# A change to a kernel

A Trainium2 kernel in raw Bass. Each change is traced through the code before it is run; then its result is given, and at the end why.

## The inputs

The reference program's inputs, by name, type and shape:

~~~text
L0_attn_x: float32 [8, 512, 128]
L0_attn_Wq: float32 [128, 128]
L0_attn_bq: float32 [128]
L0_attn_Wk: float32 [128, 128]
L0_attn_bk: float32 [128]
L0_attn_Wv: float32 [128, 128]
L0_attn_bv: float32 [128]
L0_attn_Wo: float32 [128, 128]
L0_attn_bo: float32 [128]
L0_ffn_conv_w: float32 [128, 128, 3]
L0_ffn_conv_b: float32 [128]
L0_ffn_wqkv: float32 [384, 128]
L0_ffn_bqkv: float32 [384]
L0_ffn_wo: float32 [128, 128]
L0_ffn_bo: float32 [128]
L0_ffn_ln1_g: float32 [128]
L0_ffn_ln1_b: float32 [128]
L0_ffn_gate_w: float32 [128, 8]
L0_ffn_gate_b: float32 [8]
L0_ffn_w1: float32 [8, 128, 512]
L0_ffn_b1: float32 [8, 512]
L0_ffn_w2: float32 [8, 512, 128]
L0_ffn_b2: float32 [8, 128]
L0_ffn_ln2_g: float32 [128]
L0_ffn_ln2_b: float32 [128]
~~~

## The kernel

This version passes the check below. Parts that the changes do not touch are left out, as marked.

~~~python
from contextlib import ExitStack
import numpy as np
import concourse.bass as bass
from concourse import mybir
ALU = mybir.AluOpType
ACT = mybir.ActivationFunctionType
AX = mybir.AxisListType
F32 = mybir.dt.float32
F32R = mybir.dt.float32r
B, S, D = 8, 512, 128
H, DH = 16, 8
E, FF = 8, 512
TC = S // 128
FC = FF // 128
G, HG = 4, 4
SEG, DIL = 64, 4
EPS = 1e-5
SCALE = float(DH) ** -0.5
UNITS = 2 * B
Q_HI, Q_LO = (0, 1), (2,)
K_HI, K_LO = (1, 2), (0,)
RUNS = ((Q_HI, Q_LO), (K_HI, K_LO))
PAIRS = H // 2
VC = DH + 1
QUARTER = 32
PRODUCT_ROWS = 3 * DH
MAX_ROW, MAX_ROWS = 94, 4
FREE_ROW = 88
FOR_MAX = ((0, PRODUCT_ROWS), (32, 32 + PRODUCT_ROWS))
FOR_PROBS = ((64, 96), (96, 98 + PRODUCT_ROWS))
DATA_AT = ((0, 32), (64, 98))
LOAD_CHUNKS = (((0, 5), (5, PAIRS)), ((0, 4), (4, PAIRS)))
CHUNK_LOADS = 16 * 2 * 2
TICKS = 64
P2_AT = 24
PV_LAG = 5
EXPERTS_AT = 112
DOWN_LAG = 6
RING = 4
GATE_RING = 4
MID_FIRST = 6
AT = {
    "f_load": -46, "f_stats": -47.5, "f_centre": -44.5, "f_rs": -46.5, "f_norm": -40.5, "f_xT": -36.5,
    "f_xh": -37, "f_xl": -36.5, "f_conv": -28, "f_ch": -28, "f_cl": -28, "f_q": -25.5, "f_q1": -26, "f_q2": -26,
    "f_k": -23, "f_k1": -23, "f_k2": -23, "f_qs": -25, "f_ks": -22, "f_v": -6, "f_vs": -6, "ctx0": 59.5,
    "ctx1": 89, "cT": 90.5, "x1": 93.5, "x1p": 92.5, "x1T": 94.5, "c_stats": 94.5, "c_centre": 95.5, "c_rs": 95,
    "c_norm": 98.5, "xnT": 107.5, "x1h": 109, "x1l": 110.5, "gate": 112, "lg": 111.5, "eg": 112.5, "pr": 114,
    "prT": 118, "prTs": 116.5, "gate_out": 119, "gate_in": 120, "e_load": 180, "e_T": 183.5, "e_t": 183.5,
    "e_stats": 183.5, "e_centre": 183.5, "e_rs": 184.5, "e_zb": 179, "e_norm": 185.5, "e_zg": 187, "e_x": 187,
    "e_store": 187.5, "m_load": 0, "m_stats": 0.5, "m_centre": 4, "m_rs": 3, "m_norm": 4.5, "m_xT": 9,
    "m_xh": 9, "m_xl": 10, "m_q": 11.5, "m_mq": 11.5, "m_k": 14, "m_qk": 14, "m_s": 15, "m_sc": 15.5,
    "m_load2": 22, "m_ex": 19.5, "m_sum": 21.5, "m_w": 22.5, "m_v": 26, "m_o": 26, "m_out": 34, "m_t": 34,
    "m_x": 32, "m_store": 37, "nm_split": -5.5,
}
class Unit:
    def __init__(self, number, parity):
        self.n, self.parity = number, parity
    def count(self, per_unit, k):
        return per_unit * self.n + k
def wait(eng, sem, value):
    if isinstance(value, int) and value <= 0:
        return
    eng.wait_ge(sem, value)
def macaron(nc, x, Wq, bq, Wk, bk, Wv, bv, Wo, bo, conv_w, conv_b, wqkv, bqkv, wo, bo2, ln1_g, ln1_b,
            gate_w, gate_b, w1, b1, w2, b2, ln2_g, ln2_b, out):
    with ExitStack() as ctx:
        def sb(name, shape, dt=F32):
            return ctx.enter_context(nc.sbuf_tensor(name, shape, dt))
        def psum(name):
            return ctx.enter_context(nc.psum_tensor(name, [128, 512], F32))
        def sem(name):
            return ctx.enter_context(nc.semaphore(name))
        score1 = ctx.enter_context(nc.psum_tensor("score1", [128, 2, 512], F32))
        score2 = ctx.enter_context(nc.psum_tensor("score2", [128, 2, 512], F32))
        ctx_ps = psum("ctx_ps")
        hid_y = ctx.enter_context(nc.psum_tensor("hid_y", [128, 2, 512], F32))
        hid_ps, y_ps = hid_y[:, 0, :], hid_y[:, 1, :]
        misc = psum("misc")
        w1h, w1l = sb("w1h", [128, E * FF], F32R), sb("w1l", [128, E * FF], F32R)
        w2h, w2l = sb("w2h", [128, E * FC, D], F32R), sb("w2l", [128, E * FC, D], F32R)
# ... lines 81 to 86 left out
        NV = E * FC + 10 + E
        cols = sb("cols", [128, NV])
        (V_CONV, V_BQ, V_BK, V_BV, V_G1, V_B1, V_MBQ, V_MBK, V_MBV) = range(E * FC, E * FC + 9)
        V_B2, V_BO = E * FC + 9, E * FC + 9 + E
# ... lines 91 to 96 left out
        resid = sb("resid", [128, S])
        f_xn = sb("f_xn", [128, S])
# ... lines 99 to 104 left out
        V = [sb(f"V{p}", [128, TC, H // 2, 3 * VC]) for p in range(2)]
# ... lines 106 to 119 left out
        hidh, hidl = sb("hidh", [128, RING, S], F32R), sb("hidl", [128, RING, S], F32R)
        gate_b128 = sb("gate_b128", [128, GATE_RING, S])
        gated = sb("gated", [128, S])
        yacc = [sb(f"yacc{p}", [128, S]) for p in range(2)]
        zn = x1n
        m_xn = sb("m_xn", [128, S])
        mxh, mxl = xh[:, 1:S + 1], xl[:, 1:S + 1]
        mq = rest
        NSG = S // SEG
# ... lines 129 to 139 left out
        dram = [nc.dram_tensor(f"{n}_dram", [3, DH, H, S], F32).ap() for n in ("q_parts", "k_parts")]
        stream = nc.dram_tensor("stream_dram", [B, S, D], F32).ap()
        gate_dram = nc.dram_tensor("gate_dram", [E, S], F32).ap()
        s = {}
        for n in """
            ld_x ld_vec ld_small ld_conv ld_qkv ld_wo ld_mid ld_bc
            zero_v zero_ctx set_wo set_bo fills_in ident_ready held_dve held_sp consts pads_zero
            heads_ready mask_ready g2_half
            set_turned set_cols set_ch set_cl set_qh set_ql set_mh set_ml
# ... lines 149 to 151 left out
            f_xn f_xT f_xh f_xl f_conv f_c f_ch f_cl f_qk f_p1 f_p2 f_v f_vs
            a_s1 a_max a_n1 a_n2 a_nmT a_mr a_m_in a_s2 a_s2_first a_exp a_exp_first a_pv a_ctx a_rden a_norm
            c_cT c_x1 c_x1p c_x1T c_xn c_xnT c_x1h c_x1f c_x1l gate_out
            c_gate f_in e_in e_stored m_in m_in2 m_stored c_lg c_gmax c_lg2 c_eg c_gsum c_ginv c_pr c_prT c_prTs
            h_mm h_hi h_hi_cast h_full h_lo h_lo_alone y_mm y_gated y_acc
            e_T e_t e_zn e_zg e_zb e_x
            m_xn m_xT m_xh m_xl m_q m_mq m_k m_qk m_s m_max m_sc m_ex m_sum m_inv m_wt m_w m_v m_o m_out m_t
            m_x
        """.split():
            assert n not in s, n
            s[n] = sem(n)
        def col(k):
            return cols[:, k:k + 1]
        def chunk(ap, c):
            return ap[:, c * 128:(c + 1) * 128]
        def rows_of(dram, b):
            at = dram[b:b + 1] if isinstance(b, int) else dram[bass.ds(b, 1)]
            return at.rearrange("a (c p) d -> p (a c) d", p=128)
        def chunks(tile):
            return tile[:].rearrange("p (c d) -> p c d", c=TC)
        s["pack_in"] = [[sem(f"pack_in_{use}{c}") for c in range(2)] for use in ("max", "probs")]
        s["parts_out"] = [sem("q_parts_out"), sem("k_parts_out")]
        s["gate_in"] = [sem(f"gate_in{k}") for k in range(GATE_RING)]
        s["ld_w"] = [sem(f"ld_w{k}") for k in range(GATE_RING)]
        LAST_UNIT = UNITS - 1
        NM_AT = {19 + 16 * g: g for g in range(G)}
        CTX_TURN = {AT["ctx0"]: 0, AT["ctx1"]: 1}
        def misc_use(op, free, per, k, mid=False):
            at, back = AT[op] % TICKS, int(AT[op] // TICKS)
            return at, ("mid", back) if mid else back, free, per, k
        misc_uses = sorted(
            [(at % TICKS, at // TICKS, "a_mr", 4, g + 1) for at, g in NM_AT.items()]
            + [misc_use("x1", "c_x1p", 1, 1), misc_use("x1T", "c_cen", 1, 1), misc_use("xnT", "c_x1f", 1, 1), misc_use("gate", "c_lg", 1, 1),
               misc_use("prT", "c_prTs", 1, 1), misc_use("e_T", "e_t", 1, 1), misc_use("f_xT", "f_xl", 1, 1),
               misc_use("f_conv", "f_cl", 1, 1), misc_use("f_q", "f_p2", 2, 1), misc_use("f_k", "f_p2", 2, 2),
               misc_use("f_v", "f_vs", 1, 1)]
            + [misc_use(op, free, 1, 1, mid=True) for op, free in
# ... lines 189 to 191 left out
        def in_iteration(i0, back):
            if isinstance(back, tuple):
                return MID_FIRST <= i0 - back[1] < MID_FIRST + B
            return 0 <= i0 - back <= LAST_UNIT
        def wait_misc(pe, tick, i, i0):
            before = [(t, b, n, per, k, 0) for t, b, n, per, k in misc_uses if t < tick]
            earlier = [(t, b, n, per, k, 1) for t, b, n, per, k in misc_uses]
            for t, b, n, per, k, ago in reversed(earlier + before):
                if in_iteration(i0 - ago, b):
                    u = i - ago - (MID_FIRST + b[1] if isinstance(b, tuple) else b)
                    wait(pe, s[n], per * u + k)
                    return
        def run(eng, iteration):
            for i in range(-1, UNITS + 2):
                iteration(i, i % 2, i)
        def walk(i, parity, i0, unit_tick, mid_tick=None):
            for t in (h / 2 if h % 2 else h // 2 for h in range(2 * TICKS)):
                for back in (0, -1):
                    if mid_tick and in_iteration(i0, ("mid", back)):
                        mid_tick(t + TICKS * back, Unit(i - back - MID_FIRST, parity), t, i, i0)
                for back in (2, 1, 0, -1):
                    if in_iteration(i0, back):
                        unit_tick(t + TICKS * back, Unit(i - back, (parity - back) % 2), t, i, i0)
        def staged(k):
            return gate_b128[:, k % GATE_RING, :], s["ld_w"][k % GATE_RING], 16 * (k // GATE_RING + 1)
        def split_of(k):
            if k < E:
                return [w[:, k * FF:(k + 1) * FF] for w in (w1h, w1l)]
            return [w[:, (k - E) * FC:(k - E + 1) * FC, :].rearrange("p f d -> p (f d)") for w in (w2h, w2l)]
        FIRST_ALONE = (LAST_UNIT - 1) * E * FC + (2 * TICKS - EXPERTS_AT) // 2
        def alone(u, n):
            return isinstance(u.n, int) and u.n * E * FC + n >= FIRST_ALONE
        EARLY_MAX = 32 + (EXPERTS_AT - TICKS) // 2
        EARLY_EXP = 32 + (EXPERTS_AT - TICKS - P2_AT) // 2
        def banks_for_max(k):
            return hid_y if k < EARLY_MAX and k % 2 else score1
        def hid_bank(u, n):
            return score1[:, 0, :] if alone(u, n) and n % 2 else hid_ps
        def evicted_twice(u, n):
            return alone(u, n) or n % 2 == 0
        def wait_hi(eng, u, n):
            k = u.n * E * FC + n
            if alone(u, n):
                wait(eng, s["h_hi"], FIRST_ALONE // 2 + k - FIRST_ALONE + 1)
            else:
                wait(eng, s["h_hi" if evicted_twice(u, n) else "h_hi_cast"], k // 2 + 1)
        def wait_lo(eng, u, k):
            if alone(u, k - 1):
                wait(eng, s["h_lo_alone"], u.n * E * FC + k - FIRST_ALONE)
            else:
                wait(eng, s["h_lo"], u.count(32, k))
        def by_offset(ap):
            return ap.rearrange("p (n s r) -> p n r s", n=NSG, r=DIL)
        def over_steps(v):
            return v[:].unsqueeze(3).to_broadcast([128, NSG, DIL, SEG // DIL])
        def centre(eng, key, n, dst, src=None):
            mv = ln[key][1]
            wait(eng, s[f"{key}_mv"], n + 1)
            eng.tensor_tensor(chunks(dst), chunks(src or dst), mv[:, :, 0:1].to_broadcast([128, TC, D]), ALU.subtract)\
                .then_inc(s[f"{key}_cen"], 1)
        def normalise(eng, key, n, dst, done):
            rs = ln[key][2]
            wait(eng, s[f"{key}_cen"], n + 1)
            wait(eng, s[f"{key}_rs"], n + 1)
            eng.tensor_tensor(chunks(dst), chunks(dst), rs[:].unsqueeze(2).to_broadcast([128, TC, D]), ALU.mult)\
                .then_inc(s[done], 1)
        def scale_out(eng, u):
            wait(eng, s["e_zn"], u.count(1, 1))
            wait(eng, s["g2_half"], 2)
            eng.tensor_tensor(chunks(zn), chunks(zn), g2_b[:].unsqueeze(1).to_broadcast([128, TC, D]), ALU.mult)\
                .then_inc(s["e_zg"], 1)
        def add_out(eng, u):
            wait(eng, s["e_zg"], u.count(1, 1))
            wait(eng, s["e_zb"], u.count(1, 1))
            eng.tensor_tensor(resid[:], resid[:], zn[:], ALU.add).then_inc(s["e_x"], 1)
        SPLIT_EVERY = TICKS // (2 * E)
        LOADS_AT = {-19: (0, 0, 0), -16: (1, 0, 0), -7: (0, 1, 0), -6: (1, 1, 0),
# ... lines 269 to 271 left out
        def _(sp):
            def load(dst, src, name):
                sp.dma_start(dst, src).then_inc(s[name], 16)
            def row(v):
                return v.rearrange("(a n) -> a n", a=1)
# ... lines 277 to 297 left out
            load(gb_b[:], gate_b.partition_broadcast(128), "ld_bc")
            load(mwo[:], Wo, "ld_small")
            load(gws[:], gate_w, "ld_small")
            load(stream[B // 2:], x[B // 2:], "ld_x")
            sp.wait_ge(s["consts"], 4)
            ones, zeros = gated[0:MAX_ROW + MAX_ROWS - FREE_ROW, :], m_xn[0:MAX_ROW - FREE_ROW, :]
            for dst, src in ((Kp, ones), (Qp, zeros)):
                n = src.shape[0]
                sp.dma_start(dst[FREE_ROW:FREE_ROW + n].bitcast(F32), src.unsqueeze(1).to_broadcast([n, PAIRS, S]))\
                    .then_inc(s["fills_in"], 16)
            def wait_sp(sem, value):
                wait(sp, sem, value)
                sp.sem_inc(s["held_sp"], 1)
            def tick(T, u, t, i, i0):
                for k, at in ((0, AT["f_qs"]), (1, AT["f_ks"])):
                    if T == at:
                        for use in s["pack_in"]:
                            for chunk_in in use:
                                wait_sp(chunk_in, u.count(CHUNK_LOADS, 0))
                        for part, written in enumerate(("f_p1", "f_p2")):
                            wait_sp(s[written], u.count(2, k + 1))
                            for run in RUNS[k][part]:
                                sp.dma_start(dram[k][run].rearrange("d h q -> h d q"),
                                             parts[k][:, part, :].bitcast(F32)).then_inc(s["parts_out"][k], 16)
                if T in LOADS_AT:
                    k, use, chunk = LOADS_AT[T]
                    lo, hi = LOAD_CHUNKS[use][chunk]
                    wait_sp(s["parts_out"][k], u.count(48, 48))
                    wait_sp(s[("a_s1", "a_s2")[use]], (u.n - 1) * 32 + TC * hi)
                    for half, at in enumerate(DATA_AT[use]):
                        sp.dma_start((Qp, Kp)[k][at:at + PRODUCT_ROWS, lo:hi, :].bitcast(F32)
                                     .rearrange("p i q -> p (i q)"),
                                     dram[k][:, :, PAIRS * half + lo:PAIRS * half + hi, :]
                                     .rearrange("a d i q -> (a d) (i q)")).then_inc(s["pack_in"][use][chunk], 16)
                if T - 1 in NM_AT:
                    g = NM_AT[T - 1]
                    wait_sp(s["a_mr"], u.count(4, g + 1))
                    sp.dma_start(Qp[MAX_ROW:MAX_ROW + MAX_ROWS, 2 * g:2 * g + 2, :].bitcast(F32), m_rows[:])\
                        .then_inc(s["a_m_in"], 16)
                if T == AT["gate_out"]:
                    wait_sp(s["c_prTs"], u.count(1, 1))
                    wait_sp(s["y_gated"], u.count(8, 0))
                    sp.dma_start(gate_dram.rearrange("e (c t) -> c e t", c=TC), gateT).then_inc(s["gate_out"], 16)
                for e in range(E):
                    if T == (AT["gate_in"] if e < GATE_RING else EXPERTS_AT + DOWN_LAG + 7 + 8 * (e - GATE_RING)):
                        if e == 0:
                            wait_sp(s["gate_out"], u.count(16, 16))
                            if i0 < 2:
                                sp.wait_ge(s["set_wl"], 2 * E)
                        if e >= GATE_RING:
                            wait_sp(s["y_gated"], u.count(8, e - GATE_RING + 1))
                        sp.dma_start(gate_b128[:, e % GATE_RING, :], gate_dram[e].partition_broadcast(128))\
                            .then_inc(s["gate_in"][e % GATE_RING], 16)
                if T == AT["f_load"] and i0 >= 0:
                    wait_sp(s["f_xT"], u.count(1, 0))
                    if i0 < MID_FIRST:
                        sp.dma_start(chunks(f_xn), rows_of(x, u.n % B)).then_inc(s["f_in"], 16)
                    else:
                        sp.wait_ge(s["ld_x"], 16)
                        wait_sp(s["m_stored"], (u.n - (B - 2)) * 16)
                        sp.dma_start(chunks(f_xn), rows_of(stream, u.n % B)).then_inc(s["f_in"], 16)
                if T == AT["e_load"]:
                    wait_sp(s["e_stored"], u.count(16, 0))
                    if i0 > MID_FIRST:
                        wait_sp(s["m_stored"], ended_mids(i, i0) * 16 + 16)
                    src = rows_of(x, u.n % B) if i0 < MID_FIRST else rows_of(stream, u.n % B)
                    sp.dma_start(chunks(resid), src).then_inc(s["e_in"], 16)
                if T == AT["e_store"]:
                    wait_sp(s["e_x"], u.count(1, 1))
                    sp.dma_start(rows_of(out, u.n % B), chunks(resid)).then_inc(s["e_stored"], 16)
            def ended_mids(i, i0):
                return i - MID_FIRST + 1 if i0 < MID_FIRST + B else B
            def mid(T, b, t, i, i0):
                if T == AT["m_load"]:
                    wait_sp(s["fills_in"], 32)
                    wait_sp(s["e_stored"], (b.n + 1) * 16)
                    wait_sp(s["m_out"], b.count(1, 0))
                    sp.dma_start(chunks(m_xn), rows_of(out, b.n % B)).then_inc(s["m_in"], 16)
                if T == AT["m_load2"]:
                    wait_sp(s["e_stored"], (i - 2) * 16)
                    sp.dma_start(chunks(resid), rows_of(out, b.n % B)).then_inc(s["m_in2"], 16)
                if T == AT["m_store"]:
                    wait_sp(s["m_x"], b.count(1, 1))
                    sp.dma_start(rows_of(stream, b.n % B), chunks(resid)).then_inc(s["m_stored"], 16)
            sp.sem_inc(s["m_stored"], 16)
            run(sp, lambda i, p, i0: walk(i, p, i0, tick, mid))
            sp.wait_ge(s["e_stored"], 16 * UNITS)
        @block.gpsimd
        def _(pool):
            pool.memset(ident[:], 0.0).then_inc(s["ident_ready"], 1)
# ... lines 388 to 391 left out
            pool.memset(eps_t[:], EPS).then_inc(s["consts"], 1)
            pool.memset(gated[0:QUARTER, :], 1.0).then_inc(s["consts"], 1)
            pool.memset(m_xn[0:QUARTER, :], 0.0).then_inc(s["consts"], 1)
            def load_expert(k):
                src = w1[k] if k < E else w2[k - E].rearrange("(f p) d -> p f d", p=128)
                dst, loaded, _ = staged(k)
                if k >= E:
                    dst = dst.rearrange("p (f d) -> p f d", f=FC)
                if k >= GATE_RING:
                    pool.wait_ge(s["set_wl"], k + 1 - GATE_RING)
                pool.dma_start(dst, src).then_inc(loaded, 16)
# ... lines 403 to 416 left out
            def inv_std(key, n):
                _, mv, ve, rs = ln[key]
                wait(pool, s["consts"], 2)
                wait(pool, s[f"{key}_mv"], n + 1)
                pool.tensor_tensor(ve[:], mv[:, :, 1], eps_t[:], ALU.add).then_inc(s[f"{key}_ve"], 1)
                wait(pool, s[f"{key}_ve"], n + 1)
                pool.tensor_tensor(ve[:], ve[:], minus_half[:], ALU.pow).then_inc(s[f"{key}_rs"], 1)
            def tick(T, u, t, i, i0):
                if i0 == 0 and T == t and t % SPLIT_EVERY == 0:
                    k = t // SPLIT_EVERY
                    high, low = split_of(k)
                    pool.wait_ge(s["set_wh"], k + 1)
                    pool.tensor_tensor(low, staged(k)[0], high.bitcast(F32), ALU.subtract).then_inc(s["set_wl"], 1)
                if i0 == 0 and T == t and t % SPLIT_EVERY == 1 and t // SPLIT_EVERY + GATE_RING < 2 * E:
                    load_expert(t // SPLIT_EVERY + GATE_RING)
                if T == AT["f_rs"]:
                    inv_std("f", u.n)
                    if i0 < 0:
                        set_up()
                if T - AT["nm_split"] in NM_AT:
                    g = NM_AT[T - AT["nm_split"]]
                    high, low = nm_parts[:, :, 0, :], nm_parts[:, :, 1, :]
                    wait(pool, s["a_max"], u.count(32, 8 * g + 8))
                    wait(pool, s["a_nmT"], u.count(4, g))
                    pool.tensor_copy(high, negmax[:, g % 2, :, :]).then_inc(s["a_n1"], 1)
                    wait(pool, s["a_n1"], u.count(4, g + 1))
                    pool.tensor_tensor(low, negmax[:, g % 2, :, :], high.bitcast(F32), ALU.subtract)\
                        .then_inc(s["a_n2"], 1)
                if T == AT["f_centre"] and u.n > 0:
                    centre(pool, "f", u.n, f_xn)
                if T == AT["f_norm"] and u.n > 0:
                    normalise(pool, "f", u.n, f_xn, "f_xn")
                if T == AT["c_rs"]:
                    inv_std("c", u.n)
                m = T - EXPERTS_AT - 1
                if 0 <= m < 64 and m % 2 == 0 and not alone(u, m // 2):
                    n = m // 2
                    wait_hi(pool, u, n)
                    wait(pool, s["h_full"], u.count(32, n + 1))
                    wait(pool, s["y_mm"], u.count(32, n + 1 - RING))
                    pool.tensor_tensor(hidl[:, n % RING, :], hid[:, n % 2, :], hidh[:, n % RING, :].bitcast(F32),
                                       ALU.subtract).then_inc(s["h_lo"], 1)
                m = T - EXPERTS_AT - DOWN_LAG - 7
                if 0 <= m < 64 and m % 8 == 0:
                    e = m // 8
                    wait(pool, s["y_gated"], u.count(8, e + 1))
                    wait(pool, s["y_acc"], u.count(8, e))
                    ya = yacc[u.parity]
                    pool.tensor_tensor(ya[:], ya[:], gated[:], ALU.add).then_inc(s["y_acc"], 1)
                if T == AT["e_rs"]:
                    inv_std("e", u.n)
                if T == AT["e_zb"]:
                    wait(pool, s["e_in"], u.count(16, 16))
                    wait(pool, s["g2_half"], 2)
                    pool.tensor_tensor(chunks(resid), chunks(resid), b2_b[:].unsqueeze(1).to_broadcast([128, TC, D]),
                                       ALU.add).then_inc(s["e_zb"], 1)
                if T == AT["e_zg"] and i0 <= LAST_UNIT + 1:
                    scale_out(pool, u)
                if T == AT["e_x"] and i0 <= LAST_UNIT + 1:
                    add_out(pool, u)
            def mid(T, b, t, i, i0):
                if T == AT["m_centre"]:
                    centre(pool, "m", b.n, m_xn)
                if T == AT["m_rs"]:
                    inv_std("m", b.n)
                if T == AT["m_norm"]:
                    normalise(pool, "m", b.n, m_xn, "m_xn")
                if T == AT["m_w"]:
                    wait(pool, s["m_wt"], b.count(1, 1))
                    pool.tensor_tensor(by_offset(m_xn[:]), by_offset(m_xn[:]), over_steps(mwt), ALU.mult)\
                        .then_inc(s["m_w"], 1)
                if T == AT["m_x"]:
                    wait(pool, s["m_t"], b.count(1, 1))
                    wait(pool, s["m_in2"], b.count(16, 16))
                    pool.tensor_tensor(resid[:], resid[:], mq[:], ALU.add).then_inc(s["m_x"], 1)
            run(pool, lambda i, p, i0: walk(i, p, i0, tick, mid))
        @block.scalar
        def _(act):
            def set_up():
                act.wait_ge(s["set_turned"], 1)
                act.activation(cwh[:].rearrange("p j o -> p (j o)"), turned_conv[:, 0:3 * D], ACT.Copy)\
                    .then_inc(s["set_ch"], 1)
                act.wait_ge(s["set_turned"], 2)
                act.activation(qkh[:].rearrange("p j o -> p (j o)"), turned_qkv[:, 0:2 * D], ACT.Copy)\
                    .then_inc(s["set_qh"], 1)
                act.wait_ge(s["set_cols"], 1)
            def tick(T, u, t, i, i0):
# ... lines 504 to 575 left out
                if T == AT["prTs"]:
                    wait(act, s["c_prT"], u.count(1, 1))
                    wait(act, s["gate_out"], u.count(16, 0))
                    wait(act, s["m_x"], min(i - MID_FIRST + 1, B))
                    act.activation(gateT, misc[0:TC * E, 0:128], ACT.Copy).then_inc(s["c_prTs"], 1)
                m = T - EXPERTS_AT
                if 0 <= m < 64 and m % 2 == 0:
                    n = m // 2
                    wait(act, s["h_mm"], u.count(32, n + 1))
                    if evicted_twice(u, n):
                        wait(act, s["y_mm"], u.count(32, n + 1 - RING))
                        act.activation(hidh[:, n % RING, :], hid_bank(u, n)[:], ACT.Relu, bias=col(n))\
                            .then_inc(s["h_hi"], 1)
                    wait_lo(act, u, n - 1)
                    act.activation(hid[:, n % 2, :], hid_bank(u, n), ACT.Relu, bias=col(n))\
                        .then_inc(s["h_full"], 1)
                if T == AT["e_t"]:
                    wait(act, s["e_T"], u.count(1, 1))
                    if i0 < UNITS + 1:
                        wait(act, s["c_xnT"], u.n + 2)
                    act.activation(zn[:], misc[:], ACT.Copy).then_inc(s["e_t"], 1)
            def mid(T, b, t, i, i0):
                if T == AT["m_xh"]:
                    wait(act, s["m_xT"], b.count(1, 1))
                    wait(act, s["f_conv"], b.n + MID_FIRST + 1)
                    act.activation(mxh, misc[:], ACT.Copy).then_inc(s["m_xh"], 1)
                if T == AT["m_mq"]:
                    wait(act, s["m_q"], b.count(1, 1))
                    wait(act, s["gate_out"], 16 * (b.n + MID_FIRST - 1))
                    act.activation(mq[:], misc[:], ACT.Identity, bias=col(V_MBQ)).then_inc(s["m_mq"], 1)
                if T == AT["m_ex"]:
                    wait(act, s["m_sc"], b.count(1, 1))
                    act.activation(m_xn[:], m_xn[:], ACT.Exp, scale=SCALE).then_inc(s["m_ex"], 1)
            def iteration(i, p, i0):
                if i0 == 0:
                    act.wait_ge(s["set_turned"], 4)
                    act.wait_ge(s["set_ml"], 1)
                walk(i, p, i0, tick, mid)
            run(act, iteration)
        @block.vector
        def _(dve):
# ... lines 617 to 636 left out
            def set_up_rest():
                dve.wait_ge(s["set_turned"], 4)
                dve.tensor_copy(woT[:], turned_wo).then_inc(s["set_wo"], 1)
                dve.wait_ge(s["set_mh"], 1)
                dve.tensor_tensor(mwl[:], mws, mwh[:].bitcast(F32), ALU.subtract).then_inc(s["set_ml"], 1)
                dve.wait_ge(s["heads_ready"], 3)
                dve.tensor_reduce(dil_mask[:], heads8[:].rearrange("p (a r d) -> p r a d", r=DIL, d=DH), AX.XY,
                                  ALU.max).then_inc(s["mask_ready"], 1)
                dve.wait_ge(s["ld_bc"], 16 * 4)
            def moments(key, n, src):
                st, mv, _, _ = ln[key]
                for c in range(TC):
                    last = dve.bn_stats(st[:, c, :], src(c))
                last.then_inc(s[f"{key}_bn"], 1)
                wait(dve, s[f"{key}_bn"], n + 1)
                dve.sem_inc(s["held_dve"], 1)
                for c in range(TC):
                    last = dve.bn_aggr(mv[:, c, :], st[:, c, :])
                last.then_inc(s[f"{key}_mv"], 1)
            def tick(T, u, t, i, i0):
# ... lines 657 to 662 left out
                if 0 <= m < 64 and m % 2 == 0 and alone(u, m // 2):
                    n = m // 2
                    wait(dve, s["y_mm"], u.count(32, n + 1 - RING))
                    wait_hi(dve, u, n)
                    wait(dve, s["h_full"], u.count(32, n + 1))
                    dve.tensor_tensor(hidl[:, n % RING, :], hid[:, n % 2, :],
                                      hidh[:, n % RING, :].bitcast(F32), ALU.subtract).then_inc(s["h_lo_alone"], 1)
                m = T - EXPERTS_AT - DOWN_LAG - 6
                if 0 <= m < 64 and m % 8 == 0:
                    e = m // 8
                    wait(dve, s["y_mm"], u.count(32, 4 * e + 4))
                    wait(dve, s["gate_in"][e % GATE_RING], u.count(32, 16 * (e // GATE_RING + 1)))
                    wait(dve, s["y_acc"], u.count(8, e))
                    if i0 < 2:
                        dve.wait_ge(s["fills_in"], 32)
                    dve.scalar_tensor_tensor(out=gated[:], in0=y_ps, scalar=col(V_B2 + e),
                                             in1=gate_b128[:, e % GATE_RING, :], op0=ALU.add, op1=ALU.mult)\
                        .then_inc(s["y_gated"], 1)
                if T == AT["e_stats"]:
                    wait(dve, s["e_t"], u.count(1, 1))
                    moments("e", u.n, lambda c: chunk(zn, c))
                if T == AT["e_centre"]:
                    centre(dve, "e", u.n, zn)
                if T == AT["e_norm"]:
                    normalise(dve, "e", u.n, zn, "e_zn")
                if T == AT["e_zg"] and i0 > LAST_UNIT + 1:
# ... lines 689 to 691 left out
                if T == 0 and u.n == 0:
                    dve.wait_ge(s["set_bo"], 1)
                    dve.tensor_tensor(bo_col[:], col(V_BO), turned_bo, ALU.add).then_inc(s["set_bo"], 1)
                if 0 <= T < 64 and T % 2 == 0:
                    k = T // 2
# ... lines 697 to 744 left out
                    dve.tensor_reduce(gmax[:], lg[:], AX.X, ALU.max).then_inc(s["c_gmax"], 1)
# ... lines 746 to 750 left out
                    dve.tensor_reduce(gsum[:], eg[:], AX.X, ALU.add).then_inc(s["c_gsum"], 1)
# ... lines 752 to 781 left out
                            set_up_rest()
            def mid(T, b, t, i, i0):
                if T == AT["m_stats"]:
                    wait(dve, s["m_in"], b.count(16, 16))
                    moments("m", b.n, lambda c: chunk(m_xn, c))
                if T == AT["m_xl"]:
                    wait(dve, s["m_xh"], b.count(1, 1))
                    dve.tensor_tensor(mxl, misc[:], mxh.bitcast(F32), ALU.subtract).then_inc(s["m_xl"], 1)
                if T == AT["m_qk"]:
                    wait(dve, s["m_k"], b.count(1, 1))
                    wait(dve, s["m_mq"], b.count(1, 1))
                    dve.scalar_tensor_tensor(out=mq[:], in0=misc[:], scalar=col(V_MBK), in1=mq[:],
                                             op0=ALU.add, op1=ALU.mult).then_inc(s["m_qk"], 1)
                if T == AT["m_sc"]:
                    wait(dve, s["m_s"], b.count(1, 1))
                    dve.tensor_reduce(mmax[:], by_offset(misc[:]), AX.X, ALU.max).then_inc(s["m_max"], 1)
                    wait(dve, s["m_max"], b.count(1, 1))
                    dve.tensor_tensor(by_offset(m_xn[:]), by_offset(misc[:]), over_steps(mmax), ALU.subtract)\
                        .then_inc(s["m_sc"], 1)
                if T == AT["m_sum"]:
                    wait(dve, s["m_ex"], b.count(1, 1))
                    dve.tensor_reduce(msum[:], by_offset(m_xn[:]), AX.X, ALU.add).then_inc(s["m_sum"], 1)
                    wait(dve, s["m_sum"], b.count(1, 1))
                    dve.reciprocal(minv[:], msum[:]).then_inc(s["m_inv"], 1)
                    wait(dve, s["m_inv"], b.count(1, 1))
                    wait(dve, s["mask_ready"], 1)
                    dve.tensor_tensor(mwt[:], minv[:], dil_mask[:].unsqueeze(1).to_broadcast([128, NSG, DIL]),
                                      ALU.mult).then_inc(s["m_wt"], 1)
                if T == AT["m_o"]:
                    wait(dve, s["m_v"], b.count(1, 1))
                    wait(dve, s["m_w"], b.count(1, 1))
                    dve.scalar_tensor_tensor(out=m_xn[:], in0=misc[:], scalar=col(V_MBV), in1=m_xn[:],
                                             op0=ALU.add, op1=ALU.mult).then_inc(s["m_o"], 1)
                if T == AT["m_t"]:
                    wait(dve, s["m_out"], b.count(1, 1))
                    dve.tensor_tensor(mq[:].rearrange("p (c d) -> p c d", c=TC),
                                      misc[:].rearrange("p (c d) -> p c d", c=TC),
                                      mbo_b[:].unsqueeze(1).to_broadcast([128, TC, D]), ALU.add)\
                        .then_inc(s["m_t"], 1)
            run(dve, lambda i, p, i0: walk(i, p, i0, tick, mid))
        @block.tensor
        def _(pe):
            def three(dst, hi, lo, rhi, rlo, start=True, stop=True, before_rlo=None):
                pe.matmul(dst, hi, rhi, start=start, stop=False)
                pe.matmul(dst, lo, rhi, start=False, stop=False)
                if before_rlo:
                    wait(pe, *before_rlo)
                return pe.matmul(dst, hi, rlo, start=False, stop=stop)
# ... lines 830 to 843 left out
            def pack_ready(use, n, pair):
                for chunk_in, (first_pair, _) in zip(s["pack_in"][use], LOAD_CHUNKS[use]):
                    if pair == first_pair:
                        wait(pe, chunk_in, (n + 1) * CHUNK_LOADS)
            def ready_for_max(n, k):
                pair, qc = divmod(k, TC)
                if qc == 0:
                    pack_ready(0, n, pair)
                at = 32 * n + k
                wait(pe, s["a_max"], at - 1 if at < EARLY_MAX else at)
            def scores_for_max(n, k):
                pair, qc = divmod(k, TC)
                for half, (first, end) in enumerate(FOR_MAX):
                    last = pe.matmul(banks_for_max(32 * n + k)[:, half, :],
                                     Qp[first:end, pair, qc * 128:(qc + 1) * 128],
                                     Kp[first:end, pair, :], start=True, stop=True)
                last.then_inc(s["a_s1"], 1)
            def ready_for_probs(n, k):
                g, (kc, j) = k // 8, divmod(k % 8, 2)
                if kc == 0:
                    pack_ready(1, n, 2 * g + j)
                if k % 8 == 0:
                    wait(pe, s["a_m_in"], (n * G + g + 1) * 16)
                if 32 * n + k >= EARLY_EXP:
                    wait(pe, s["a_exp"], 32 * n + k)
            def scores_for_probs(n, k):
                g, (kc, j) = k // 8, divmod(k % 8, 2)
                early = 32 * n + k < EARLY_EXP
                for half, (first, end) in enumerate(FOR_PROBS):
                    if early:
                        wait(pe, s[("a_exp_first", "a_exp")[half]], 32 * n + k)
                    last = pe.matmul(score2[:, half, :], Kp[first:end, 2 * g + j, kc * 128:(kc + 1) * 128],
                                     Qp[first:end, 2 * g + j, :], start=True, stop=True)
                    if early and half == 0:
                        last.then_inc(s["a_s2_first"], 1)
                last.then_inc(s["a_s2"], 1)
            pe.wait_ge(s["ident_ready"], 2)
            def tick(T, u, t, i, i0):
# ... lines 882 to 986 left out
                if 0 <= m < 64 and m % 2 == 0:
# ... lines 988 to 993 left out
                    if alone(u, n) and not alone(u, n - 1):
                        wait(pe, s["a_max"], 32 * UNITS)
                    wait(pe, s["h_full"], u.count(32, n - 1 if alone(u, n - 1) else n))
                    w = slice(n * 128, (n + 1) * 128)
                    three(hid_bank(u, n), w1h[:, w], w1l[:, w], x1h[:], x1l[:],
                          before_rlo=(s["c_x1l"], u.count(1, 1)) if n == 0 else None).then_inc(s["h_mm"], 1)
                m = T - EXPERTS_AT - DOWN_LAG
                if 0 <= m < 64 and m % 2 == 0:
                    n = m // 2
                    e, f = divmod(n, FC)
                    wait_lo(pe, u, n + 1)
                    if f == 0:
                        wait(pe, s["y_gated"], u.count(8, e))
                        if i0 < 2:
                            wait(pe, s["set_wl"], 2 * E)
                    three(y_ps, w2h[:, n, :], w2l[:, n, :], hidh[:, n % RING, :], hidl[:, n % RING, :],
                          start=(f == 0), stop=(f == FC - 1)).then_inc(s["y_mm"], 1)
            def mid(T, b, t, i, i0):
                if T == AT["m_xT"]:
                    wait_misc(pe, t, i, i0)
                    wait(pe, s["m_xn"], b.count(1, 1))
                    for c in range(TC):
                        last = pe.transpose(chunk(misc, c), chunk(m_xn, c), ident[:])
                    last.then_inc(s["m_xT"], 1)
                for k, at, done in ((0, AT["m_q"], "m_q"), (1, AT["m_k"], "m_k"), (2, AT["m_v"], "m_v")):
                    if T == at:
                        wait_misc(pe, t, i, i0)
                        wait(pe, s["m_xl"], b.count(1, 1))
                        three(misc[:], mwh[:, k, :], mwl[:, k, :], mxh, mxl).then_inc(s[done], 1)
                if T == AT["m_s"]:
                    wait_misc(pe, t, i, i0)
                    wait(pe, s["m_qk"], b.count(1, 1))
                    pe.matmul(misc[:], heads8[:], mq[:], start=True, stop=True).then_inc(s["m_s"], 1)
                if T == AT["m_out"]:
                    wait_misc(pe, t, i, i0)
                    wait(pe, s["m_o"], b.count(1, 1))
                    for c in range(TC):
                        last = pe.matmul(chunk(misc, c), chunk(m_xn, c), mwo[:], start=True, stop=True)
                    last.then_inc(s["m_out"], 1)
            run(pe, lambda i, p, i0: walk(i, p, i0, tick, mid))
_INS = ["L0_attn_x", "L0_attn_Wq", "L0_attn_bq", "L0_attn_Wk", "L0_attn_bk", "L0_attn_Wv", "L0_attn_bv",
# ... lines 1035 to 1037 left out
def kernel(**inputs):
    import concourse.bacc as bacc
    from concourse.bass_utils import run_bass_kernel_spmd
    nc = bacc.Bacc("TRN2", target_bir_lowering=False, num_devices=1)
    arrays, args = {}, []
    for name in _INS:
        a = np.ascontiguousarray(inputs[name])
        arrays[f"in_{name}"] = a
        args.append(nc.dram_tensor(f"in_{name}", a.shape, mybir.dt.from_np(a.dtype), kind="ExternalInput").ap())
    args.append(nc.dram_tensor("out", (B, S, D), F32, kind="ExternalOutput").ap())
    macaron(nc, *args)
    return run_bass_kernel_spmd(nc, [arrays], core_ids=[0]).results[0]["out"]
~~~

## The check

Each version is built for the chip and then run in the instruction-level simulator with its race detector on. The run must end, and the outputs must be finite and agree with the reference within bounds. A version can fail by a data race, a semaphore race, a deadlock, NaN or inf, wrong values, a read of memory that it has not written, or a refusal by the build. The simulator fills memory that was never written with NaN and refuses most reads of bytes that still belong to an earlier tile.

## Change 1, to the kernel above

~~~diff
--- before.py
+++ after.py
@@ -45,11 +45,11 @@
     "f_k": -23, "f_k1": -23, "f_k2": -23, "f_qs": -25, "f_ks": -22, "f_v": -6, "f_vs": -6, "ctx0": 59.5,
     "ctx1": 89, "cT": 90.5, "x1": 93.5, "x1p": 92.5, "x1T": 94.5, "c_stats": 94.5, "c_centre": 95.5, "c_rs": 95,
     "c_norm": 98.5, "xnT": 107.5, "x1h": 109, "x1l": 110.5, "gate": 112, "lg": 111.5, "eg": 112.5, "pr": 114,
-    "prT": 118, "prTs": 116.5, "gate_out": 119, "gate_in": 120, "e_load": 180, "e_T": 183.5, "e_t": 183.5,
+    "prT": 118, "prTs": 116.5, "gate_out": 119, "gate_in": 120, "e_load": 180, "e_T": 183.5,
     "e_stats": 183.5, "e_centre": 183.5, "e_rs": 184.5, "e_zb": 179, "e_norm": 185.5, "e_zg": 187, "e_x": 187,
-    "e_store": 187.5, "m_load": 0, "m_stats": 0.5, "m_centre": 4, "m_rs": 3, "m_norm": 4.5, "m_xT": 9,
+    "e_store": 187.5, "m_stats": 0.5, "m_centre": 4, "m_rs": 3, "m_norm": 4.5, "m_xT": 9,
     "m_xh": 9, "m_xl": 10, "m_q": 11.5, "m_mq": 11.5, "m_k": 14, "m_qk": 14, "m_s": 15, "m_sc": 15.5,
-    "m_load2": 22, "m_ex": 19.5, "m_sum": 21.5, "m_w": 22.5, "m_v": 26, "m_o": 26, "m_out": 34, "m_t": 34,
+    "m_ex": 19.5, "m_sum": 21.5, "m_w": 22.5, "m_v": 26, "m_o": 26, "m_out": 34, "m_t": 34,
     "m_x": 32, "m_store": 37, "nm_split": -5.5,
 }
 class Unit:
@@ -142,7 +142,7 @@
         gate_dram = nc.dram_tensor("gate_dram", [E, S], F32).ap()
         s = {}
         for n in """
-            ld_x ld_vec ld_small ld_conv ld_qkv ld_wo ld_mid ld_bc
+            ld_vec ld_small ld_conv ld_qkv ld_wo ld_mid ld_bc
             zero_v zero_ctx set_wo set_bo fills_in ident_ready held_dve held_sp consts pads_zero
             heads_ready mask_ready g2_half
             set_turned set_cols set_ch set_cl set_qh set_ql set_mh set_ml
@@ -152,9 +152,9 @@
             f_xn f_xT f_xh f_xl f_conv f_c f_ch f_cl f_qk f_p1 f_p2 f_v f_vs
             a_s1 a_max a_n1 a_n2 a_nmT a_mr a_m_in a_s2 a_s2_first a_exp a_exp_first a_pv a_ctx a_rden a_norm
             c_cT c_x1 c_x1p c_x1T c_xn c_xnT c_x1h c_x1f c_x1l gate_out
-            c_gate f_in e_in e_stored m_in m_in2 m_stored c_lg c_gmax c_lg2 c_eg c_gsum c_ginv c_pr c_prT c_prTs
+            c_gate f_in e_in e_stored m_stored c_lg c_gmax c_lg2 c_eg c_gsum c_ginv c_pr c_prT c_prTs
             h_mm h_hi h_hi_cast h_full h_lo h_lo_alone y_mm y_gated y_acc
-            e_T e_t e_zn e_zg e_zb e_x
+            e_T e_zn e_zg e_zb e_x
             m_xn m_xT m_xh m_xl m_q m_mq m_k m_qk m_s m_max m_sc m_ex m_sum m_inv m_wt m_w m_v m_o m_out m_t
             m_x
         """.split():
@@ -182,7 +182,7 @@
         misc_uses = sorted(
             [(at % TICKS, at // TICKS, "a_mr", 4, g + 1) for at, g in NM_AT.items()]
             + [misc_use("x1", "c_x1p", 1, 1), misc_use("x1T", "c_cen", 1, 1), misc_use("xnT", "c_x1f", 1, 1), misc_use("gate", "c_lg", 1, 1),
-               misc_use("prT", "c_prTs", 1, 1), misc_use("e_T", "e_t", 1, 1), misc_use("f_xT", "f_xl", 1, 1),
+               misc_use("prT", "c_prTs", 1, 1), misc_use("e_T", "e_cen", 1, 1), misc_use("f_xT", "f_xl", 1, 1),
                misc_use("f_conv", "f_cl", 1, 1), misc_use("f_q", "f_p2", 2, 1), misc_use("f_k", "f_p2", 2, 2),
                misc_use("f_v", "f_vs", 1, 1)]
             + [misc_use(op, free, 1, 1, mid=True) for op, free in
@@ -227,6 +227,8 @@
             return hid_y if k < EARLY_MAX and k % 2 else score1
         def hid_bank(u, n):
             return score1[:, 0, :] if alone(u, n) and n % 2 else hid_ps
+        def y_bank(u, e):
+            return score1[:, 1, :] if alone(u, e * FC) and e % 2 else y_ps
         def evicted_twice(u, n):
             return alone(u, n) or n % 2 == 0
         def wait_hi(eng, u, n):
@@ -255,6 +257,13 @@
             wait(eng, s[f"{key}_rs"], n + 1)
             eng.tensor_tensor(chunks(dst), chunks(dst), rs[:].unsqueeze(2).to_broadcast([128, TC, D]), ALU.mult)\
                 .then_inc(s[done], 1)
+        def ends(u, e):
+            return u.n == LAST_UNIT and e == E - 1
+        def add_gated(eng, u, e):
+            wait(eng, s["y_gated"], u.count(8, e + 1))
+            wait(eng, s["y_acc"], u.count(8, e))
+            ya = yacc[u.parity]
+            eng.tensor_tensor(ya[:], ya[:], gated[:], ALU.add).then_inc(s["y_acc"], 1)
         def scale_out(eng, u):
             wait(eng, s["e_zn"], u.count(1, 1))
             wait(eng, s["g2_half"], 2)
@@ -298,7 +307,6 @@
             load(gb_b[:], gate_b.partition_broadcast(128), "ld_bc")
             load(mwo[:], Wo, "ld_small")
             load(gws[:], gate_w, "ld_small")
-            load(stream[B // 2:], x[B // 2:], "ld_x")
             sp.wait_ge(s["consts"], 4)
             ones, zeros = gated[0:MAX_ROW + MAX_ROWS - FREE_ROW, :], m_xn[0:MAX_ROW - FREE_ROW, :]
             for dst, src in ((Kp, ones), (Qp, zeros)):
@@ -308,6 +316,8 @@
             def wait_sp(sem, value):
                 wait(sp, sem, value)
                 sp.sem_inc(s["held_sp"], 1)
+            def stream_in(n):
+                return rows_of(x, n) if n < B else rows_of(stream, n - B)
             def tick(T, u, t, i, i0):
                 for k, at in ((0, AT["f_qs"]), (1, AT["f_ks"])):
                     if T == at:
@@ -350,38 +360,21 @@
                             .then_inc(s["gate_in"][e % GATE_RING], 16)
                 if T == AT["f_load"] and i0 >= 0:
                     wait_sp(s["f_xT"], u.count(1, 0))
-                    if i0 < MID_FIRST:
-                        sp.dma_start(chunks(f_xn), rows_of(x, u.n % B)).then_inc(s["f_in"], 16)
-                    else:
-                        sp.wait_ge(s["ld_x"], 16)
-                        wait_sp(s["m_stored"], (u.n - (B - 2)) * 16)
-                        sp.dma_start(chunks(f_xn), rows_of(stream, u.n % B)).then_inc(s["f_in"], 16)
+                    wait_sp(s["m_stored"], (u.n - B + 1) * 16)
+                    sp.dma_start(chunks(f_xn), stream_in(u.n)).then_inc(s["f_in"], 16)
                 if T == AT["e_load"]:
-                    wait_sp(s["e_stored"], u.count(16, 0))
-                    if i0 > MID_FIRST:
-                        wait_sp(s["m_stored"], ended_mids(i, i0) * 16 + 16)
-                    src = rows_of(x, u.n % B) if i0 < MID_FIRST else rows_of(stream, u.n % B)
-                    sp.dma_start(chunks(resid), src).then_inc(s["e_in"], 16)
-                if T == AT["e_store"]:
+                    wait_sp(s["m_stored"], min(u.n, B) * 16)
+                    wait_sp(s["e_stored"], (u.n - B) * 16)
+                    sp.dma_start(chunks(resid), stream_in(u.n)).then_inc(s["e_in"], 16)
+                if T == AT["e_store"] and u.n >= B:
                     wait_sp(s["e_x"], u.count(1, 1))
                     sp.dma_start(rows_of(out, u.n % B), chunks(resid)).then_inc(s["e_stored"], 16)
-            def ended_mids(i, i0):
-                return i - MID_FIRST + 1 if i0 < MID_FIRST + B else B
             def mid(T, b, t, i, i0):
-                if T == AT["m_load"]:
-                    wait_sp(s["fills_in"], 32)
-                    wait_sp(s["e_stored"], (b.n + 1) * 16)
-                    wait_sp(s["m_out"], b.count(1, 0))
-                    sp.dma_start(chunks(m_xn), rows_of(out, b.n % B)).then_inc(s["m_in"], 16)
-                if T == AT["m_load2"]:
-                    wait_sp(s["e_stored"], (i - 2) * 16)
-                    sp.dma_start(chunks(resid), rows_of(out, b.n % B)).then_inc(s["m_in2"], 16)
                 if T == AT["m_store"]:
                     wait_sp(s["m_x"], b.count(1, 1))
                     sp.dma_start(rows_of(stream, b.n % B), chunks(resid)).then_inc(s["m_stored"], 16)
-            sp.sem_inc(s["m_stored"], 16)
             run(sp, lambda i, p, i0: walk(i, p, i0, tick, mid))
-            sp.wait_ge(s["e_stored"], 16 * UNITS)
+            sp.wait_ge(s["e_stored"], 16 * B)
         @block.gpsimd
         def _(pool):
             pool.memset(ident[:], 0.0).then_inc(s["ident_ready"], 1)
@@ -457,12 +450,8 @@
                     pool.tensor_tensor(hidl[:, n % RING, :], hid[:, n % 2, :], hidh[:, n % RING, :].bitcast(F32),
                                        ALU.subtract).then_inc(s["h_lo"], 1)
                 m = T - EXPERTS_AT - DOWN_LAG - 7
-                if 0 <= m < 64 and m % 8 == 0:
-                    e = m // 8
-                    wait(pool, s["y_gated"], u.count(8, e + 1))
-                    wait(pool, s["y_acc"], u.count(8, e))
-                    ya = yacc[u.parity]
-                    pool.tensor_tensor(ya[:], ya[:], gated[:], ALU.add).then_inc(s["y_acc"], 1)
+                if 0 <= m < 64 and m % 8 == 0 and not ends(u, m // 8):
+                    add_gated(pool, u, m // 8)
                 if T == AT["e_rs"]:
                     inv_std("e", u.n)
                 if T == AT["e_zb"]:
@@ -476,7 +465,9 @@
                     add_out(pool, u)
             def mid(T, b, t, i, i0):
                 if T == AT["m_centre"]:
-                    centre(pool, "m", b.n, m_xn)
+                    wait(pool, s["fills_in"], 32)
+                    wait(pool, s["m_out"], b.count(1, 0))
+                    centre(pool, "m", b.n, m_xn, resid)
                 if T == AT["m_rs"]:
                     inv_std("m", b.n)
                 if T == AT["m_norm"]:
@@ -487,7 +478,6 @@
                         .then_inc(s["m_w"], 1)
                 if T == AT["m_x"]:
                     wait(pool, s["m_t"], b.count(1, 1))
-                    wait(pool, s["m_in2"], b.count(16, 16))
                     pool.tensor_tensor(resid[:], resid[:], mq[:], ALU.add).then_inc(s["m_x"], 1)
             run(pool, lambda i, p, i0: walk(i, p, i0, tick, mid))
         @block.scalar
@@ -589,11 +579,6 @@
                     wait_lo(act, u, n - 1)
                     act.activation(hid[:, n % 2, :], hid_bank(u, n), ACT.Relu, bias=col(n))\
                         .then_inc(s["h_full"], 1)
-                if T == AT["e_t"]:
-                    wait(act, s["e_T"], u.count(1, 1))
-                    if i0 < UNITS + 1:
-                        wait(act, s["c_xnT"], u.n + 2)
-                    act.activation(zn[:], misc[:], ACT.Copy).then_inc(s["e_t"], 1)
             def mid(T, b, t, i, i0):
                 if T == AT["m_xh"]:
                     wait(act, s["m_xT"], b.count(1, 1))
@@ -675,14 +660,17 @@
                     wait(dve, s["y_acc"], u.count(8, e))
                     if i0 < 2:
                         dve.wait_ge(s["fills_in"], 32)
-                    dve.scalar_tensor_tensor(out=gated[:], in0=y_ps, scalar=col(V_B2 + e),
+                    dve.scalar_tensor_tensor(out=gated[:], in0=y_bank(u, e), scalar=col(V_B2 + e),
                                              in1=gate_b128[:, e % GATE_RING, :], op0=ALU.add, op1=ALU.mult)\
                         .then_inc(s["y_gated"], 1)
+                    if ends(u, e):
+                        add_gated(dve, u, e)
                 if T == AT["e_stats"]:
-                    wait(dve, s["e_t"], u.count(1, 1))
-                    moments("e", u.n, lambda c: chunk(zn, c))
+                    wait(dve, s["e_T"], u.count(1, 1))
+                    moments("e", u.n, lambda c: chunk(misc, c))
                 if T == AT["e_centre"]:
-                    centre(dve, "e", u.n, zn)
+                    wait(dve, s["c_xnT"], min(u.n + 2, UNITS))
+                    centre(dve, "e", u.n, zn, misc)
                 if T == AT["e_norm"]:
                     normalise(dve, "e", u.n, zn, "e_zn")
                 if T == AT["e_zg"] and i0 > LAST_UNIT + 1:
@@ -782,8 +770,8 @@
                             set_up_rest()
             def mid(T, b, t, i, i0):
                 if T == AT["m_stats"]:
-                    wait(dve, s["m_in"], b.count(16, 16))
-                    moments("m", b.n, lambda c: chunk(m_xn, c))
+                    wait(dve, s["e_x"], b.count(1, 1))
+                    moments("m", b.n, lambda c: chunk(resid, c))
                 if T == AT["m_xl"]:
                     wait(dve, s["m_xh"], b.count(1, 1))
                     dve.tensor_tensor(mxl, misc[:], mxh.bitcast(F32), ALU.subtract).then_inc(s["m_xl"], 1)
@@ -1003,10 +991,10 @@
                     e, f = divmod(n, FC)
                     wait_lo(pe, u, n + 1)
                     if f == 0:
-                        wait(pe, s["y_gated"], u.count(8, e))
+                        wait(pe, s["y_gated"], u.count(8, e - 1 if alone(u, e * FC) else e))
                         if i0 < 2:
                             wait(pe, s["set_wl"], 2 * E)
-                    three(y_ps, w2h[:, n, :], w2l[:, n, :], hidh[:, n % RING, :], hidl[:, n % RING, :],
+                    three(y_bank(u, e), w2h[:, n, :], w2l[:, n, :], hidh[:, n % RING, :], hidl[:, n % RING, :],
                           start=(f == 0), stop=(f == FC - 1)).then_inc(s["y_mm"], 1)
             def mid(T, b, t, i, i0):
                 if T == AT["m_xT"]:
~~~

### Trace

**Step 1. The diff, hunk by hunk.**
- `AT`: drops `e_t`, `m_load`, `m_load2`. `MID_FIRST = 6` and `TICKS = 64` are not in any hunk.
- Semaphore names: drops `ld_x`, `m_in`, `m_in2`, `e_t`.
- `misc_uses`: the freeing semaphore of `e_T` becomes `e_cen`.
- New `y_bank`: `score1[:, 1, :]` for odd experts where `alone`.
- New `ends` and `add_gated`: the last `y_acc` add moves to the vector engine.
- SP: the `stream[B // 2:]` preload goes, `stream_in` is new, and `f_load`, `e_load`, `e_store` get new waits. `m_load`, `m_load2`, `ended_mids` and `sp.sem_inc(s["m_stored"], 16)` go. The final wait is `16 * B`.
- Pool: `m_centre` reads `resid` and writes `m_xn`; `m_x` loses its `m_in2` wait.
- Scalar: the copy `misc` to `zn` goes.
- Vector: `e_stats` and `e_centre` read `misc`; `m_stats` reads `resid` after `e_x`; the gated multiply reads `y_bank`.
- PE: down-projections write `y_bank`, with a wait one expert looser where `alone`.

**Step 2. Names.** `e_cen` is formed by `centre` as `s[f"{key}_cen"]`, and the old code already called it with key `e`, so the semaphore exists. The printed uses of `e_t`, `m_in`, `m_in2`, `ld_x` and `ended_mids` are all removed by the diff. Unseen lines could hold others; nothing printed shows one.

**Step 3. `e_T` and `misc`.** Unit n has T = 183.5 at back 2, t = 55.5, iteration n+2. The vector engine waits `e_T` n+1, runs `bn_stats` over four 128-column chunks of `misc`, waits `c_xnT` min(n+2, 16), then subtracts into `zn`. For n = 0 that needs `c_xnT` 2. Unit 1's `xnT` is at T = 107.5, iteration 2, t = 43.5, which lies before t = 55.5 in PE order. The next user of `misc`, `f_v` at t = 58, goes through `wait_misc`, which now names `e_cen`. The operands are one PSUM and one SBUF tensor, and the Trainium skill's PSUM page limits a VectorE instruction to one tensor input from PSUM. That limit is kept. The removed scalar copy carried the `c_xnT` wait, and `wait(dve, s["c_xnT"], min(u.n + 2, UNITS))` takes its place.

**Step 4. `y_bank`.** `FIRST_ALONE` = 14*32 + (128-112)//2 = 456, hence unit 14, n = 8. The first odd `alone` expert is e = 3 of unit 14. `score1` bank 1 was last read by the max scores of unit 15. PE waits `a_max` 512 ahead of the first `alone` hidden matmul, n = 8, and the down-projection for e = 3 is issued later. Bank reuse at e = 5 needs `y_gated` e-1 = 4 of that unit, which includes e = 3. At e = 2 the wait is for 1, meaning only e = 0 is done; e = 2 uses `y_ps`, last read by e = 1, since e = 1 is not `alone` (n = 4, 452 < 456). Does anything order PE's write for e = 2 after the read for e = 1? `wait(pe, s["y_gated"], u.count(8, e - 1))` gives 14*8+1, which covers e = 0 only. The hidden ring's waits reach `y_mm`, not `y_gated`, directly. The vector engine does the `alone` low parts: the down-projection n = 8 waits `wait_lo(pe, u, 9)`, so `h_lo_alone` for n = 8. In vector order that subtract is at T = 112+1+16 = 129 or near it (the line setting `m` is left out), while the e = 1 multiply is at T = 112+6+6+8 = 132. The ordering is therefore not shown. This is a possible race, but only in iteration 16.

**Step 5. `ends`.** Unit 15, e = 7: the vector engine increments `y_gated` to 128, then `add_gated` waits 128 and `y_acc` 127, which is Pool's e = 6 add. Pool skips its own add. The total is unchanged and nothing circular appears.

**Step 6. `e_load` on SP by hand.** The lines are `wait_sp(s["m_stored"], min(u.n, B) * 16)` then `wait_sp(s["e_stored"], (u.n - B) * 16)`. T = 180 gives back 2, t = 52.
- Unit 0, iteration 2: values 0 and -128, both skipped by `wait`. `resid` loads from `x[0]`.
- Unit 1, iteration 3: the value is 16, so SP emits `wait_ge(m_stored, 16)`.

Who increments `m_stored`? The initial `sp.sem_inc(s["m_stored"], 16)` is deleted. The only printed increment left is `m_store`'s DMA, at T = 37.

**Step 7. When `m_store` is issued.** `in_iteration` for mids is `MID_FIRST <= i0 - back[1] < MID_FIRST + B`, so with back 0 it first holds at i0 = 6. T = 37 can only come with back 0, because back -1 gives T = t - 64 < 0. Mid 0's store is therefore in SP's stream in iteration 6, behind the wait of iteration 3 on the same queue. Could another engine raise `m_stored`? No printed line of Pool, scalar, vector or PE increments it. SP blocks itself at iteration 3, t = 52.

**Step 8. Spread of the block.** SP issues no later DMA. Pool's `e_zb` for unit 1 waits `e_in` 32, of which only 16 arrives. The pack loads and `gate_in` stop too, and the others run dry. The last line, `sp.wait_ge(s["e_stored"], 16 * B)`, is never reached; no `e_store` has been issued, since `u.n >= B` is false for unit 1.

**Step 9. The mid schedule otherwise.** Mid b in iteration b+6 reads `resid` after `e_x` b+1, but `e_x` of unit b+3 lies in iteration b+5. Without the SP block `resid` would hold unit b+3's rows. The new code suits mids that start right after their unit, and the constant stays at 6. This would be wrong data, later than step 6.

**Step 10. Before the block.** Up to iteration 3 no mid work runs on any engine. The `fills_in` waits for `gated` stay under `i0 < 2`, and `m_centre` has its own. The first `resid` load has no earlier user, and unit 0's `e_x` is guarded by `e_zb` and `e_zg`. No earlier fault is visible.

**Step 11. Weighing.** The stall in step 6 is certain on every schedule: a queue waits for an increment that only its own later instruction makes. It comes in iteration 3, ahead of the possible PSUM race in iteration 16 (step 4) and the stale `resid` in iteration 6 (step 9). The forecast is a deadlock on `m_stored`.

Verdict before the run: it deadlocks (chance of passing: 3 in 100).

### Result

The version deadlocked.

~~~text
DeadlockException: Deadlock detected!
simulate(): machine quiescent with 26 timeline(s) still parked — deadlock:
  core 0 I-10468: parked on SemWait { wait: SyncWait { sync_type: semaphore, id: 205, ant_name: Some("h_full"), wait_mode: sem_ge_imm, wait_value: Some(68), wait_reg: None }, receive_overhead_ns: 11 }
  core 0 I-15912: parked on SemWait { wait: SyncWait { sync_type: semaphore, id: 210, ant_name: Some("y_acc"), wait_mode: sem_ge_imm, wait_value: Some(16), wait_reg: None }, receive_overhead_ns: 29 }
  core 0 I-2590: parked on SemWait { wait: SyncWait { sync_type: semaphore, id: 190, ant_name: Some("e_in"), wait_mode: sem_ge_imm, wait_value: Some(32), wait_reg: None }, receive_overhead_ns: 8 }
  core 0 I-529: parked on SemWait { wait: SyncWait { sync_type: semaphore, id: 192, ant_name: Some("m_stored"), wait_mode: sem_ge_imm, wait_value: Some(16), wait_reg: None }, receive_overhead_ns: 0 }
[cut]
~~~

## Trying a fix

Steps 6 and 7 found it: `m_stored` at 16 is unit 1's `e_load` on SP, and `e_in` at 32 is Pool's `e_zb` behind it. `MID_FIRST` must put mid 0's store in iteration 3. Step 4's early `y_gated` wait is mended too.

~~~diff
--- before.py
+++ after.py
@@ -39,5 +39,5 @@
 RING = 4
 GATE_RING = 4
-MID_FIRST = 6
+MID_FIRST = 3
 AT = {
     "f_load": -46, "f_stats": -47.5, "f_centre": -44.5, "f_rs": -46.5, "f_norm": -40.5, "f_xT": -36.5,
@@ -992,5 +992,5 @@
                     wait_lo(pe, u, n + 1)
                     if f == 0:
-                        wait(pe, s["y_gated"], u.count(8, e - 1 if alone(u, e * FC) else e))
+                        wait(pe, s["y_gated"], u.count(8, e - 1 if alone(u, (e - 1) * FC) else e))
                         if i0 < 2:
                             wait(pe, s["set_wl"], 2 * E)
~~~

Mid b now starts in iteration b+3, after unit b's `e_x` at t = 59 of iteration b+2, and stores at t = 37, ahead of the next `e_load` at t = 52. This cures step 9's stale `resid` too. For e = 2 of unit 14 the PE wait returns to its old count, whose multiply needs only earlier PE work. The printed waits using `MID_FIRST` follow it; a left-out line tied to iteration 6 is the main risk. Chance of passing: 88 in 100.

The patched version passed the check.

The pass confirms that `MID_FIRST = 3` clears the stall and keeps the new mid schedule, in simulation only and not on a chip. The `y_gated` hunk restores the old 114 for expert 2 of unit 14 and gives up that early start. No run tested it alone; its need rests on a left-out line. "Needs only earlier PE work" is too narrow: that multiply also waits on `gate_in` and `y_acc`.

## Why change 1 failed

The deciding rule comes from the code: a queue cannot pass a wait that only its own later instruction meets. Before the change, the initial increment of `m_stored` and the count by `ended_mids` in the `e_load` wait kept every wait on `m_stored` within the increments that SP had issued before it. A chip would hang too.

The trace in hindsight. Steps 6 and 7 decided it and hold, and step 8's account of Pool is borne out by the messages. One detail of step 1 is false: `e_store` gets no new wait, only the condition `u.n >= B`, which step 8 uses correctly; the verdict does not rest on it. Step 4 rested partly on a left-out line setting `m`. Its arithmetic recounts: 456 is unit 14, n = 8, and expert 2 waits for `y_gated` 113, covering expert 0 of that unit but not expert 1. No run shows that race; the patched version waits for 114 there and does not have it. Step 9's wrong `resid` rows were not reached by a run either, and with `MID_FIRST = 3` the order that gave them is gone. Step 2's doubt about unseen uses of removed names is settled, since the program built and ran.

To carry over. When a change drops a semaphore's initial increment or adds a wait for a later pipeline stage, compute the iteration and tick of each nonzero wait and of the last increment that its count needs, and check that on a shared queue the increment comes first. Recheck the constant that places the stage, even if no hunk touches it.
